# A change to a kernel

A Trainium2 kernel in raw Bass. Each change is traced through the code before it is run; then its result is given, and at the end why.

## The inputs

From the reference program:

~~~python
kernel_name = 'mk_vit_tower_postln_d4_tok_img1024_r4_c03c64'
~~~

The reference program's inputs, by name, type and shape:

~~~text
x: float32 [32, 3, 128, 128]
L0_tok_W: float32 [256, 768]
L0_tok_b: float32 [256]
L0_attn_qkv_w: float32 [768, 256]
L0_attn_q_norm_w: float32 [16]
L0_attn_q_norm_b: float32 [16]
L0_attn_k_norm_w: float32 [16]
L0_attn_k_norm_b: float32 [16]
L0_attn_proj_w: float32 [256, 256]
L0_attn_proj_b: float32 [256]
L0_ffn_norm_scale: float32 [256]
L0_ffn_w_router: float32 [8, 256]
L0_ffn_w_up: float32 [8, 1408, 256]
L0_ffn_w_down: float32 [8, 256, 704]
L1_attn_Wq: float32 [256, 256]
L1_attn_Wk: float32 [256, 256]
L1_attn_Wv: float32 [256, 256]
L1_attn_Wo: float32 [256, 256]
L1_attn_Wbet: float32 [256, 16]
L1_attn_Wf: float32 [256, 16]
L1_attn_norm_w: float32 [256]
L1_ffn_W_r: float32 [256, 256]
L1_ffn_W_k: float32 [256, 256]
L1_ffn_W_v: float32 [256, 256]
L1_ffn_mu_r: float32 [256]
L1_ffn_mu_k: float32 [256]
L2_attn_w_qkv: float32 [768, 256]
L2_attn_w_out: float32 [256, 256]
L2_ffn_controller: float32 [256, 16, 4]
L2_ffn_f1: float32 [256, 16, 4, 64]
L2_ffn_f2: float32 [16, 4, 64, 256]
L2_ffn_bias: float32 [16, 4, 64]
L3_attn_W: float32 [256, 256]
L3_attn_b: float32 [256]
L3_ffn_weight_int8: int8 [256, 256]
L3_ffn_weight_scale: float32 [256, 1]
L3_ffn_bias: float32 [256]
~~~

## The kernel

This version passes the check below. Parts that the changes do not touch are left out, as marked.

~~~python
from contextlib import ExitStack
import concourse.bass as bass
from concourse import mybir
ALU = mybir.AluOpType
ACT = mybir.ActivationFunctionType
AX = mybir.AxisListType
F32 = mybir.dt.float32
BF16 = mybir.dt.bfloat16
I32 = mybir.dt.int32
U32 = mybir.dt.uint32
I8 = mybir.dt.int8
P = 128
# ... lines 13 to 20 left out
HD = D // HEADS
# ... lines 22 to 36 left out
CG = 4
MAGIC = 12582912.0
class Tally:
    def __init__(self, eng, sem, turn=0, per=0):
        self.eng, self.sem, self.base, self.n = eng, sem, turn * per, 0
# ... lines 42 to 68 left out
        ins = pe.transpose(out[:, c, :], src[:, c * P:(c + 1) * P], ident)
    return ins
def attention_pe(pe, sem, turn, p, s, B, ident, ident_bf, mask, maskT, stage):
# ... lines 72 to 108 left out
    if stage == "turn_back":
        pe.wait_ge(sem("oT_copied"), v)
        transposes(pe, B[1].rearrange("p (c n) -> p c n", c=HC), s["oT"], ident, HC).then_inc(sem("o_made"), 1)
# ... lines 112 to 116 left out
def attention_act(act, sem, turn, p, s, B, stage, scale):
    v = turn * PAIR + p + 1
    if stage == "copies":
        act.wait_ge(sem("kT_made"), v)
        act.copy(s["kT"].rearrange("p c n -> p (c n)"), B[3]).then_inc(sem("kT_copied"), 1)
        act.wait_ge(sem("qT_made"), v)
        act.copy(s["qT"].rearrange("p c n -> p (c n)"), B[2]).then_inc(sem("qT_copied"), 1)
    if stage == "again":
        act.wait_ge(sem("qmT_made"), v)
        act.copy(s["qT"].rearrange("p c n -> p (c n)"), B[0]).then_inc(sem("qmT_copied"), 1)
# ... lines 127 to 134 left out
    if stage == "oT":
        act.wait_ge(sem("oT_made"), v)
        act.copy(s["oT"], B[0]).then_inc(sem("oT_copied"), 1)
    if stage == "of":
        act.wait_ge(sem("of_made"), v)
        act.copy(s["of"].rearrange("p c n -> p (c n)"), B[2][:, 0:D]).then_inc(sem("of_copied"), 1)
def attention_dve(dve, sem, turn, p, s, B, tally, stage):
# ... lines 142 to 151 left out
    if stage == "divide":
        dve.wait_ge(sem("o_made"), v)
# ... lines 154 to 161 left out
def score_matmuls(pe, S, QT, KT, masks=None):
# ... lines 163 to 176 left out
        ins = pe.transpose(out[:, c * P:(c + 1) * P], probs[:, c * P:(c + 1) * P], ident)
# ... lines 178 to 207 left out
        banks = ctx.enter_context(nc.psum_tensor("banks", [P, 8, 512], F32))
        H = sb("H", [P, T, D])
        ident = sb("ident", [P, P])
# ... lines 211 to 235 left out
def embed_and_first_attention(nc, io, banks, H, ident, minus_half, loaded, scores_all, top, which, xn_rows, fetch_constants, first_constants):
    with ExitStack() as ctx:
        def sb(name, shape, dt=F32):
            return ctx.enter_context(nc.sbuf_tensor(name, shape, dt))
        sem = Sems(nc, ctx, "a")
# ... lines 241 to 279 left out
        S = banks[:, 0:4, :]
# ... lines 281 to 304 left out
        with nc.Block() as block:
# ... lines 306 to 350 left out
            def _(pe):
# ... lines 352 to 428 left out
                def attend(t):
# ... lines 430 to 432 left out
                    weigh_values(pe, O, PT, VB[t % 2]).then_inc(sem("o_made"), 1)
# ... lines 434 to 446 left out
            def _(act):
                def copy_oT(t):
                    act.wait_ge(sem("oT_made"), t + 1)
                    act.copy(oT[:, :, :], halves(OT)).then_inc(sem("oT_copied"), 1)
                def copy_hT(t):
# ... lines 452 to 454 left out
                    act.copy(hT[:, :, :], halves(HTB)).then_inc(sem("hT_copied"), 1)
# ... lines 456 to 471 left out
                def copy_v(t):
# ... lines 473 to 475 left out
                    else:
                        act.wait_ge(sem("o_made"), t - 1)
                    for e in range(2):
                        at = slice(e * TOK, (e + 1) * TOK)
                        ins = act.copy(VB[t % 2][at, :, :, e, 0:HD],
                                       V[at, :].rearrange("p (i c x) -> p i c x", i=2, x=HD))
                    ins.then_inc(sem("v_copied"), 1)
                def copy_xnT(t):
                    act.wait_ge(sem("xnT_made"), t + 1)
                    act.copy(xnT[:, :, :], halves(XNT)).then_inc(sem("xnT_copied"), 1)
                def copy_PT(t):
                    act.wait_ge(sem("PT_made"), t + 1)
                    act.copy(PT[:, 0:4, :].rearrange("p c n -> p (c n)"), PTB[:, 0:4 * P]).then_inc(sem("PT_low"), 1)
# ... lines 489 to 508 left out
            def _(dve):
# ... lines 510 to 567 left out
                def divide(t):
                    dve.wait_ge(sem("o_made"), t + 1)
# ... lines 570 to 636 left out
def expert_layer(nc, ctx, sem, io, banks, ident, const, const_in, scores_all, top, which, gate, xn_rows, token_rows,
# ... lines 638 to 649 left out
    both = sb("both", [P, T, E], BF16)
# ... lines 651 to 786 left out
    def scalar(act):
        def copy_rows(j):
# ... lines 789 to 791 left out
            act.copy(rowsT[j % 2][:, :, :].rearrange("p c n -> p (c n)"), XT).then_inc(sem("rowsT_copied"), 1)
# ... lines 793 to 935 left out
        sem = Sems(nc, ctx, "f")
# ... lines 937 to 987 left out
                    clear(pool)
                    experts["gpsimd"](pool)
                    delta["gpsimd"](pool)
                @block.tensor
                def _(pe):
                    experts["tensor"](pe)
                    delta["tensor"](pe)
                @block.scalar
                def _(act):
                    experts["scalar"](act)
                    delta["scalar"](act)
                @block.vector
                def _(dve):
                    experts["vector"](dve)
                    delta["vector"](dve)
        perm_t = sb("perm_t", [P, T, P])
        sel = sb("sel", [P, DC, ME, T * GPT])
        f1 = [sb(f"f1_{g}", [P, ME // 4, DC, FE]) for g in range(EARLY)]
        f2 = [sb(f"f2_{g}", [2 * FE, ME // 8, D]) for g in range(EARLY)]
        f1.append(arena[:, 0:ME // 4 * DC * FE].rearrange("p (e c f) -> p e c f", c=DC, f=FE))
        f2.append(arena[:, ME // 4 * DC * FE:ME // 4 * DC * FE + ME // 8 * D].rearrange("p (e d) -> p e d", d=D))
        f_in = [sem(f"in{g}") for g in range(4)]
        def fetch_experts(sp):
            for g in range(EARLY):
                sp.dma_start(f1[g][:, :, :, :], io["f1"][g]).then_inc(f_in[g], 16)
                sp.dma_start(f2[g][:, :, :], io["f2"][g]).then_inc(f_in[g], 16)
        def next_o(sp, t):
            sp.wait_ge(sem(f"stored_o{2 * t // (IMAGES // CG)}"), 16)
            load_o(sp, t)
        middle_layers(nc, io, banks, H, ident, ident_bf, minus_half, keep, perm_t, sel, weights, next_o,
                      [sem(f"o_in{p}") for p in range(SLOTS_IN)], fetch_experts)
        last_layers(nc, io, banks, H, ident, ident_bf, minus_half, sel, perm_t, f1, f2, f_in, inter, res_x, spare)
YS = 4
CUTS = (0, 18, 36, 54)
CHUNKS_O = len(CUTS) - 1
LAST = TOK - CUTS[-1]
FOLDED = HD // 2
SUM_PARTS = ((0, 6), (6, 11), (11, HD))
def delta_front_buffers(nc, ctx):
    def sb(name, shape, dt=F32):
        return ctx.enter_context(nc.sbuf_tensor(name, shape, dt))
    ng = IMAGES // CG * TOK
    return {"w": sb("w_delta", [P, DC, 3 * D]), "w_rate": sb("w_rate", [P, DC, 2 * HEADS]), "ys": sb("ys", [P, YS, 2, D]),
            "stats": [sb(f"stats_d{p}", [P, 6]) for p in range(2)], "agg": sb("agg_d", [P, T, 2]),
            "shift": sb("shift_d", [P, T]),
            "xT": [sb(f"xT_d{p}", [P, DC, ng]) for p in range(2)], "made": sb("made", [P, 6, ng]),
            "rate_made": sb("rate_made", [2 * HEADS, ng])}
def delta_chain_buffers(nc, ctx):
    def sb(name, shape, dt=F32):
        return ctx.enter_context(nc.sbuf_tensor(name, shape, dt))
    b = {n: sb(f"chain_{n}", [P, CG, HD, TOK]) for n in "qkvo"}
    b.update({n: sb(n, [P, TOK, CG, HD]) for n in ("ka", "kb", "q_by_time")})
    b["rate"] = sb("rate", [P, CG, 2, TOK])
    b.update({n: sb(n, [P, CG, TOK]) for n in ("n2", "rn", "rn_tmp")})
    b["f"] = sb("f", [P, 2, 2, TOK])
    return b
def delta_layer(nc, sem, io, banks, H, ident, minus_half, token_rows, gate, chains, rates, front, chain, all_sent,
                stored_o, first_loads, prepare):
    IG = IMAGES // CG
    NT = IG * TOK // P
    w, w_rate, rate_made = (front[n] for n in ("w", "w_rate", "rate_made"))
    zeros = front["ys"][:, 0, :, :].rearrange("p k d -> p (k d)")
    stats, agg, shift, xT = (front[n] for n in ("stats", "agg", "shift", "xT"))
    ys = [front["ys"][:, p, :, :] for p in range(YS)]
    made_all = front["made"]
    made = [made_all[:, m, :] for m in range(6)]
    q, k, v, o = (chain[n] for n in "qkvo")
    ka, kb, qt = (chain[n] for n in ("ka", "kb", "q_by_time"))
    rate, n2, rn, tmp, f = (chain[n] for n in ("rate", "n2", "rn", "rn_tmp", "f"))
    states = "p n m -> p (n m)"
    def by_state(ap):
        return ap.rearrange("p (g v k) -> p g v k", g=CG, v=HD)
    Sc = [by_state(xT[i][:, :, :].rearrange(states)) for i in range(2)]
    flat = made_all[:, :, :].rearrange(states)
    n_prod, n_outer = CG * HD * (HD + 1), CG * HD * HD
    prod = flat[:, 0:n_prod].rearrange("p (g v k) -> p g v k", g=CG, v=HD)
    outer = by_state(flat[:, n_prod:n_prod + n_outer])
    squares = w[:, :, :].rearrange("p c n -> p (c n)")[:, 0:HD * CG * CUTS[1]].rearrange("p (d n) -> p d n", d=HD)
    last_squares = flat[:, n_prod + n_outer:n_prod + n_outer + CG * HD * LAST].rearrange("p (g d t) -> p g d t", g=CG, t=LAST)
    products = [by_state(front["ys"][:, 2 * i:2 * i + 2, :, :].rearrange("p n k d -> p (n k d)")) for i in range(2)]
# ... lines 1068 to 1079 stand in the diff
        return banks[:, t % 2, 0:D].rearrange("p (c n) -> p c n", c=DC)
    def rate_bank():
        return banks[0:2 * HEADS, 1, :]
    def ticks(steps, last):
        for tick in range(last):
            for lag, per, count, step in steps:
                if tick >= lag and (tick - lag) % per == 0 and (tick - lag) // per < count:
                    step((tick - lag) // per)
    def store_made(queue, g, m):
        queue.wait_ge(sem(f"made{m}"), g + 1)
        half = m % 2
        queue.dma_start(outs[m // 2][g, half * 8:half * 8 + 8, :, :, :].rearrange("h d b t -> (h d) b t"),
                        made[m][:, :].rearrange("p (b t) -> p b t", t=TOK)).then_inc(sem(f"stored{m}"), 16)
    def load_chain(queue, g, n, dst):
        for m in range(2):
            queue.wait_ge(sem(f"stored{2 * 'qkv'.index(n) + m}"), 16 * g + 16)
        queue.dma_start(dst[:, g, :, :].rearrange("p d t -> p (d t)"), chains[n][g]
                        ).then_inc(sem(f"chain_{n}{g}"), 16)
    def early_loads(sp):
        sp.dma_start(w[:, :, :], io["delta_w"]).then_inc(sem("weights"), 16)
        sp.dma_start(w_rate[:, :, :], io["rate_w"]).then_inc(sem("weights"), 16)
    def sync(sp):
        def load_rows(t):
            sp.dma_start(ys[t % YS][:, :, :], token_rows[0:2 * T * P, :]
                         .rearrange("(k t p) d -> t p k d", k=2, p=P)[t]).then_inc(sem(f"ys{t % YS}"), 16)
        def next_rows(t):
            sp.wait_ge(sem("added"), t + 1)
            load_rows(t + YS)
        def send_keys(g):
            store_made(sp, g, 2)
            store_made(sp, g, 3)
            sp.wait_ge(sem("rate_made"), g + 1)
            for kind in range(2):
                sp.dma_start(rates[g, kind, :, :, :].rearrange("b h t -> h b t"),
                             rate_made[kind * HEADS:(kind + 1) * HEADS, :].rearrange("h (b t) -> h b t", t=TOK)
                             ).then_inc(sem("rate_stored"), 16)
            load_chain(sp, g, "k", k)
            sp.wait_ge(sem("rate_stored"), 32 * g + 32)
            for kind in range(2):
                sp.dma_start(rate[:, g, kind, :], rates[g, kind, :, :, :].rearrange("b h t -> (b h) t")
                             ).then_inc(sem(f"rates{g}"), 16)
        all_sent(sp)
        for t in range(YS):
            load_rows(t)
        for t in range(T - YS):
            next_rows(t)
        for g in range(CG):
            send_keys(g)
        for g in range(CG):
            sp.wait_ge(sem(f"normed_o{g}"), 1)
            sp.dma_start(chains["o"][g], o[:, g, :, :].rearrange("p d t -> p (d t)")).then_inc(stored_o[g], 16)
    def tensor(pe):
        def turn(t):
            if t >= 2:
                pe.wait_ge(sem("xT_copied"), t - 1)
            if t % NT == 1 and t > NT:
                pe.wait_ge(sem("rate_made"), t // NT)
            pe.wait_ge(sem("ln_done"), t + 1)
            transposes(pe, turned_bank(t), H[:, t, :], ident[:, :], DC).then_inc(sem("xT_made"), 1)
        def project(first):
            def step(g):
                pe.wait_ge(sem("xT_copied"), NT * g + NT)
                for m in (first, first + 1):
                    if g:
                        pe.wait_ge(sem(f"made{m}"), g)
                    for c in range(DC):
                        ins = pe.matmul(banks[:, 2 + m, :], w[:, c, m * P:(m + 1) * P], xT[g % 2][:, c, :],
                                        start=(c == 0), stop=(c == 1))
                    ins.then_inc(sem(f"sums{m}"), 1)
            return step
        def project_half(half, pieces):
            at = slice(half * NT // 2 * P, (half + 1) * NT // 2 * P)
            pe.wait_ge(sem("xT_copied"), (half + 1) * NT // 2)
            for m in pieces:
                for c in range(DC):
                    ins = pe.matmul(banks[:, 2 + m, at], w[:, c, m * P:(m + 1) * P], xT[0][:, c, at],
                                    start=(c == 0), stop=(c == 1), skip_group_check=True)
                if half:
                    ins.then_inc(sem(f"sums{m}"), 1)
        def first_half(_):
            project_half(0, (2, 3, 4, 5, 0, 1))
        def second_half(first):
            def step(g):
                if g:
                    project(first)(g)
                else:
                    project_half(1, (first, first + 1))
            return step
        def rate_sums(g):
            for c in range(DC):
                ins = pe.matmul(rate_bank(), w_rate[:, c, :], xT[g % 2][:, c, :], start=(c == 0), stop=(c == 1))
            ins.then_inc(sem("rate_sums"), 1)
        def add_outer(t, h):
            pe.wait_ge(sem(f"faded{h}"), t + 1)
            pe.wait_ge(sem(f"outer_made{h}"), t + 1)
            pe.matmul(S[(t + 1) % 2][:, halves[h], :, :], ident[:, :], outer[:, halves[h], :, :], start=False,
                      stop=True, skip_group_check=True).then_inc(sem(f"state{h}"), 1)
# ... lines 1177 to 1186 stand in the diff
        def sum_squares(n, part):
            if part == 0:
                pe.wait_ge(sem("o_squared"), n + 1)
            for d in range(*SUM_PARTS[part]):
                ins = pe.matmul(o_n2(n), ident[:, :], chunk_squares(n)[:, d, :]
                                .rearrange("p (g t) -> p g t", g=CG), start=(d == 0), stop=(d == HD - 1))
            if part == len(SUM_PARTS) - 1:
                ins.then_inc(sem("o_summed"), 1)
        pe.wait_ge(sem("weights"), 32)
        ticks([(1, 1, T, turn), (3, 1, 1, first_half), (5, 4, CG, second_half(2)), (5, 4, CG, rate_sums),
               (6, 4, CG, second_half(4)), (7, 4, CG, second_half(0))], T + 4)
        pe.wait_ge(sem("zeroed"), 1)
        pe.wait_ge(sem("rate_made"), CG)
        pe.wait_ge(sem("made0"), CG)
        pe.wait_ge(sem("made1"), CG)
        for b in (1, 0):
            for h in range(2):
                ins = pe.matmul(banks[:, 2 * b + h, :], ident[:, :], zeros, start=True, stop=True)
                if b == 0:
                    ins.then_inc(sem(f"state{h}"), 1)
        for t in range(TOK):
            for h in range(2):
                add_outer(t, h)
                if t >= 2:
                    sum_folded(t - 2, h)
            for n in range(CHUNKS_O):
                if 0 <= t - CUTS[n + 1] - 6 < len(SUM_PARTS):
                    sum_squares(n, t - CUTS[n + 1] - 6)
        for h in range(2):
            sum_folded(TOK - 2, h)
    def scalar(act):
        def norm(t):
            act.wait_ge(sem("ln_shift"), t + 1)
            act.activation(H[:, t, :], H[:, t, :], ACT.Identity, bias=shift[:, t:t + 1],
                           scale=agg[:, t, 1:2]).then_inc(sem("ln_done"), 1)
        def copy_xT(t):
            act.wait_ge(sem("xT_made"), t + 1)
            g, i = t // NT, t % NT
            if g >= 2 and i == 0:
                act.wait_ge(sem("sums5"), g - 1)
            act.copy(xT[g % 2][:, :, i * P:(i + 1) * P], turned_bank(t)).then_inc(sem("xT_copied"), 1)
        def made_of(first, func):
            def step(g):
                for m in (first, first + 1):
                    act.wait_ge(sem(f"sums{m}"), g + 1)
                    if g:
                        act.wait_ge(sem(f"stored{m}"), 16 * g)
                    act.activation(made[m][:, :], banks[:, 2 + m, :], func).then_inc(sem(f"made{m}"), 1)
                if first != 2:
                    for m in (first, first + 1):
                        store_made(act, g, m)
            return step
        def rates_of(g):
            act.wait_ge(sem("rate_sums"), g + 1)
            if g:
                act.wait_ge(sem("rate_stored"), 32 * g)
            act.activation(rate_made[:, :], rate_bank(), ACT.Tanh, scale=0.5).then_inc(sem("rate_made"), 1)
        def square_keys(g):
            act.wait_ge(sem(f"chain_k{g}"), 16)
            act.square(o[:, g, :, :], k[:, g, :, :]).then_inc(sem("k_squared"), 1)
        def turn_queries(g):
            act.wait_ge(sem(f"chain_q{g}"), 16)
            act.copy(qt[:, :, g, :].rearrange("p t d -> p d t"), q[:, g, :, :]).then_inc(sem("q_turned"), 1)
        def place_values(t, h):
            return act.copy(prod[:, halves[h], :, HD], v[:, halves[h], :, t])
        def copy_out(n, h):
            if n > 2:
                act.wait_ge(sem("qs_made"), n - 2)
# ... lines 1255 to 1261 stand in the diff
                act.wait_ge(sem("o_summed"), n)
            act.square(chunk_squares(n).rearrange("p d (g t) -> p g d t", g=CG),
                       o[:, :, :, CUTS[n]:CUTS[n + 1]]).then_inc(sem("o_squared"), 1)
        ticks([(0, 1, T, norm), (1, 1, T, copy_xT), (5, 4, CG, made_of(2, ACT.Silu)), (5, 4, CG, rates_of),
               (6, 4, CG, made_of(4, ACT.Copy)), (7, 4, CG, made_of(0, ACT.Silu)), (9, 4, CG, square_keys),
               (12, 4, CG, turn_queries)], T + 9)
        act.preload_act_table_set("natural_log_exp_and_others")
        for g in range(CG):
            act.wait_ge(sem(f"chain_v{g}"), 16)
        for m in range(6):
            act.wait_ge(sem(f"stored{m}"), 16 * CG)
        for h in range(2):
            place_values(0, h).then_inc(sem("values_placed"), 1)
        for t in range(TOK):
            for h in range(2):
                act.wait_ge(sem(f"prod_made{h}"), t + 1)
                if t >= 2:
                    act.wait_ge(sem("state_copied"), 2 * t - 3 + h)
                for g in (2 * h, 2 * h + 1):
                    ins = act.activation(S[(t + 1) % 2][:, g, :, :].rearrange("p v k -> p (v k)"),
                                         S[t % 2][:, g, :, :].rearrange("p v k -> p (v k)"), ACT.Copy,
                                         scale=rate[:, g, 1, t:t + 1])
                if t + 1 < TOK:
                    act.wait_ge(sem(f"u_made{h}"), t + 1)
                    ins = place_values(t + 1, h)
                ins.then_inc(sem(f"faded{h}"), 1)
                if t:
                    copy_out(t, h)
            if t >= 3:
                store_out(t - 3)
            for n in range(CHUNKS_O):
                if t == CUTS[n + 1] + 4:
                    square_out(n)
        store_out(TOK - 3)
        store_out(TOK - 2)
        act.wait_ge(sem("o_made"), TOK - 1)
        act.wait_ge(sem("last_o"), 1)
        act.square(last_squares, o[:, :, :, CUTS[-1]:TOK]).then_inc(sem("last_squared"), 1)
        act.wait_ge(sem("on_x"), 1)
        act.activation(rn[:, :, :], n2[:, :, :], ACT.Ln).then_inc(sem("on_log"), 1)
        act.wait_ge(sem("on_log"), 1)
        act.activation(rn[:, :, :], rn[:, :, :], ACT.Exp, scale=-0.5).then_inc(sem("on_guess"), 1)
        first_loads(act)
    def vector(dve):
        once = Tally(dve, sem("dve_once"))
        def collect(t):
            p, x = t % 2, H[:, t, :]
            dve.wait_ge(sem(f"ys{t % YS}"), 16 * (t // YS) + 16)
            dve.scalar_tensor_tensor(out=x, in0=ys[t % YS][:, 0, :], scalar=gate[:, 0, t:t + 1],
                                     in1=x, op0=ALU.mult, op1=ALU.add).then_inc(sem("half_added"), 1)
            dve.wait_ge(sem("half_added"), t + 1)
            dve.scalar_tensor_tensor(out=x, in0=ys[t % YS][:, 1, :], scalar=gate[:, 1, t:t + 1],
                                     in1=x, op0=ALU.mult, op1=ALU.add).then_inc(sem("added"), 1)
            dve.wait_ge(sem("added"), t + 1)
            dve.bn_stats(stats[p][:, :], x).then_inc(sem("ln_stats"), 1)
            dve.wait_ge(sem("ln_stats"), t + 1)
            dve.bn_aggr(agg[:, t, :], stats[p][:, :]).then_inc(sem("ln_agg"), 1)
            dve.wait_ge(sem("ln_agg"), t + 1)
            dve.tensor_scalar(agg[:, t, 1:2], agg[:, t, 1:2], 0.25e-5, None, ALU.add).then_inc(sem("ln_var"), 1)
        def newton(x, y, z):
            once.mark(dve.tensor_tensor(z, y, y, ALU.mult))
            once.settle()
            once.mark(dve.scalar_tensor_tensor(out=z, in0=z, scalar=-0.5, in1=x, op0=ALU.mult, op1=ALU.mult))
            once.settle()
            once.mark(dve.scalar_tensor_tensor(out=y, in0=z, scalar=1.5, in1=y, op0=ALU.add, op1=ALU.mult))
            once.settle()
        def sum_keys(g):
            dve.wait_ge(sem("k_squared"), g + 1)
            once.mark(dve.tensor_reduce(n2[:, g, :], o[:, g, :, :].rearrange("p d t -> p t d"), AX.X, ALU.add))
            once.settle()
            once.mark(dve.tensor_scalar(n2[:, g, :], n2[:, g, :], 1e-12, None, ALU.add))
            once.settle()
            x, y = n2[:, g, :].bitcast(I32), rn[:, g, :].bitcast(I32)
            once.mark(dve.tensor_scalar(y, x, 1, None, ALU.logical_shift_right))
            once.settle()
            once.mark(dve.tensor_scalar(y, y, -1.0, float(0x5F3759DF), ALU.mult, ALU.add))
            once.settle()
            for _ in range(3):
                newton(n2[:, g, :], rn[:, g, :], tmp[:, g, :])
        def scale_keys(g):
            dve.wait_ge(sem(f"rates{g}"), 32)
            once.mark(dve.tensor_scalar(rate[:, g, 1, :], rate[:, g, 1, :], 0.5, 0.5, ALU.mult, ALU.add))
            once.settle()
            once.mark(dve.scalar_tensor_tensor(out=f[:, 0, g % 2, :], in0=rn[:, g, :], scalar=-1.0, in1=rate[:, g, 1, :],
                                               op0=ALU.mult, op1=ALU.mult))
            once.settle()
            if g >= 2:
                dve.wait_ge(sem("kb_made"), g - 1)
            dve.scalar_tensor_tensor(out=f[:, 1, g % 2, :], in0=rate[:, g, 0, :], scalar=1.0, in1=rn[:, g, :],
                                     op0=ALU.add, op1=ALU.mult).then_inc(sem("kb_scale"), 1)
# ... lines 1352 to 1358 stand in the diff
        for g in range(CG):
            sum_keys(g)
            scale_keys(g)
        once.settle()
        for m in range(6):
            dve.wait_ge(sem(f"stored{m}"), 16 * CG)
        dve.wait_ge(sem("kb_made"), CG)
        dve.wait_ge(sem("q_turned"), CG)
        dve.wait_ge(sem("values_placed"), 2)
        for t in range(TOK):
            for h in range(2):
                at = halves[h]
                dve.wait_ge(sem(f"state{h}"), t + 1)
                dve.tensor_tensor(prod[:, at, :, 0:HD], S[t % 2][:, at, :, :], bcast(ka[:, t, at, :], 2, HD),
                                  ALU.mult).then_inc(sem(f"prod_made{h}"), 1)
                dve.wait_ge(sem(f"prod_made{h}"), t + 1)
                dve.tensor_reduce(u[:, at, :], prod[:, at, :, :], AX.X, ALU.add).then_inc(sem(f"u_made{h}"), 1)
                dve.wait_ge(sem(f"u_made{h}"), t + 1)
                dve.tensor_tensor(outer[:, at, :, :], bcast(kb[:, t, at, :], 2, HD), bcast(u[:, at, :], 3, HD),
                                  ALU.mult).then_inc(sem(f"outer_made{h}"), 1)
        for n in range(CHUNKS_O - 1):
            mean_square(n)
        last = TOK - 1
        for h in range(2):
            dve.wait_ge(sem(f"state{h}"), TOK + 1)
        once.mark(dve.tensor_tensor(prod[:, :, :, 0:HD], S[TOK % 2], bcast(qt[:, last, :, :], 2, HD), ALU.mult))
        once.settle()
        dve.tensor_reduce(o[:, :, :, last], prod[:, :, :, 0:HD], AX.X, ALU.add).then_inc(sem("last_o"), 1)
        mean_square(CHUNKS_O - 1)
        dve.wait_ge(sem("last_squared"), 1)
        ends = n2[:, :, CUTS[-1]:TOK]
        once.mark(dve.tensor_reduce(ends, last_squares.rearrange("p g d t -> p g t d"), AX.X, ALU.add))
        once.settle()
        dve.tensor_scalar(ends, ends, 1.0 / HD, 1e-6, ALU.mult, ALU.add).then_inc(sem("on_x"), 1)
        dve.wait_ge(sem("on_guess"), 1)
        newton(n2[:, :, :], rn[:, :, :], tmp[:, :, :])
        for g in range(CG):
            dve.tensor_tensor(o[:, g, :, :], o[:, g, :, :], bcast(rn[:, g, :], 1, HD), ALU.mult
                              ).then_inc(sem(f"normed_o{g}"), 1)
    def gpsimd(pool):
        def rstd(t):
            pool.wait_ge(sem("ln_var"), t + 1)
            pool.tensor_tensor(agg[:, t, 1:2], agg[:, t, 1:2], minus_half[:, 0:1], ALU.pow
                               ).then_inc(sem("ln_rstd"), 1)
            pool.wait_ge(sem("ln_rstd"), t + 1)
            pool.tensor_scalar(shift[:, t:t + 1], agg[:, t, 0:1], agg[:, t, 1:2], -1.0, ALU.mult, ALU.mult
                               ).then_inc(sem("ln_shift"), 1)
        def scale_keys(g):
            pool.wait_ge(sem("kb_scale"), g + 1)
            pool.tensor_tensor(kb[:, :, g, :].rearrange("p t d -> p d t"), k[:, g, :, :],
                               bcast(f[:, 1, g % 2, :], 1, HD), ALU.mult).then_inc(sem("kb_made"), 1)
        for t in range(T):
            rstd(t)
        pool.memset(zeros, 0.0).then_inc(sem("zeroed"), 1)
        prepare(pool)
        for g in range(CG):
            if g:
                scale_keys(g - 1)
            load_chain(pool, g, "v", v)
            load_chain(pool, g, "q", q)
        scale_keys(CG - 1)
        pool.wait_ge(sem("q_turned"), CG)
        for t in range(TOK - 1):
            pool.wait_ge(sem("state_copied"), 2 * t + 2)
            if t > 1:
                pool.wait_ge(sem("o_folded"), t - 1)
            qs = products[t % 2]
            pool.tensor_tensor(qs[:, :, :, :], Sc[(t + 1) % 2][:, :, :, :], bcast(qt[:, t, :, :], 2, HD),
                               ALU.mult).then_inc(sem("qs_made"), 1)
            pool.wait_ge(sem("qs_made"), t + 1)
            pool.tensor_tensor(qs[:, :, :, 0:FOLDED], qs[:, :, :, 0:FOLDED], qs[:, :, :, FOLDED:2 * FOLDED],
                               ALU.add).then_inc(sem("qs_folded"), 1)
    return {"early_loads": early_loads, "sync": sync, "tensor": tensor, "scalar": scalar, "vector": vector,
            "gpsimd": gpsimd}
ARENA = 4620
def middle_weights(arena):
    sizes = [("delta_o_w", DC * D), ("mix_r_w", DC * D), ("mix_k_w", DC * D), ("mix_v_w", DC * D),
             ("qkv2_w", DC * 3 * D), ("out2_w", DC * D), ("control", DC * P), ("mask_image", KEYS), ("tie", P),
             ("mix_mu", 2 * DC), ("in_quad", 4), ("delta_norm_w", DC), ("parity", 2)]
    views, at = {}, 0
# ... lines 1439 to 1460 left out
def middle_layers(nc, io, banks, H, ident, ident_bf, minus_half, keep, perm_t, sel, weights, next_o, o_in, fetch_more):
    with ExitStack() as ctx:
        def sb(name, shape, dt=F32):
            return ctx.enter_context(nc.sbuf_tensor(name, shape, dt))
        sem = Sems(nc, ctx, "b")
# ... lines 1466 to 1493 left out
        S = banks[:, 0:4, :]
# ... lines 1495 to 1517 left out
        with nc.Block() as block:
# ... lines 1519 to 1548 left out
            def _(pe):
# ... lines 1550 to 1618 left out
                def attend(t):
# ... lines 1620 to 1624 left out
                    weigh_values(pe, O, PT, VB[t % 2]).then_inc(sem("o_made"), 1)
# ... lines 1626 to 1655 left out
            def _(act):
                def copy_x1T(t):
# ... lines 1658 to 1660 left out
                    act.copy(x1T[:, :, :, 1:TOK + 1].rearrange("p c i t -> p (c i) t"),
                             X1T.rearrange("p (c t) -> p c t", t=TOK)).then_inc(sem("x1T_copied"), 1)
                def copy_x2T(t):
# ... lines 1664 to 1666 left out
                    act.copy(x2T[:, :, :], halves(X2T)).then_inc(sem("x2T_copied"), 1)
# ... lines 1668 to 1674 left out
                def copy_x3T(t):
# ... lines 1676 to 1678 left out
                    act.copy(x3T[:, :, :], halves(X3T)).then_inc(sem("x3T_copied"), 1)
# ... lines 1680 to 1682 left out
                def store_selected(t):
                    act.wait_ge(sem("selected"), t + 1)
                    for k in range(2):
                        at = t * GPT + 4 * k
                        ins = act.copy(sel[:, :, :, at:at + 4],
                                       banks[:, 2 + k, :].rearrange("p (c g e) -> p c e g", c=DC, g=4))
                    ins.then_inc(sem("sel_stored"), 1)
                def copy_PT(t):
                    act.wait_ge(sem("PT_made"), t + 1)
                    if t:
                        act.wait_ge(sem("o_made"), t)
                    act.copy(PT[:, 0:4, :].rearrange("p c n -> p (c n)"), PTB[:, 0:4 * P]).then_inc(sem("PT_low"), 1)
                def copy_qk(t):
# ... lines 1696 to 1698 left out
                    act.copy(QT[:, :, :], halves(QKT[:, 0:D]))
# ... lines 1700 to 1704 left out
                def copy_oT(t):
# ... lines 1706 to 1708 left out
                    act.copy(oT[:, :, :], halves(OT)).then_inc(sem("oT_copied"), 1)
                def copy_v(t):
                    act.wait_ge(sem("v_made"), t + 1)
                    if t >= 2:
                        act.wait_ge(sem("o_made"), t - 1)
                    for e in range(2):
                        at = slice(e * TOK, (e + 1) * TOK)
                        ins = act.copy(VB[t % 2][at, :, :, e, 0:HD],
# ... lines 1717 to 1722 left out
            def _(dve):
# ... lines 1724 to 1776 left out
                def copy_PT(t):
                    dve.wait_ge(sem("PT_made"), t + 1)
                    if t:
                        dve.wait_ge(sem("o_made"), t)
# ... lines 1781 to 1793 left out
                def divide(t):
                    dve.wait_ge(sem("o_made"), t + 1)
# ... lines 1796 to 1814 left out
def last_layers(nc, io, banks, H, ident, ident_bf, minus_half, sel, perm_t, f1, f2, f_in, inter, res, spare):
    with ExitStack() as ctx:
        def sb(name, shape, dt=F32):
            return ctx.enter_context(nc.sbuf_tensor(name, shape, dt))
        sem = Sems(nc, ctx, "z")
# ... lines 1820 to 1875 left out
        with nc.Block() as block:
# ... lines 1877 to 2005 left out
            def _(act):
# ... lines 2007 to 2014 left out
                def copy_high(q):
# ... lines 2016 to 2018 left out
                    act.copy(res[q % 3].rearrange("p (j h) d -> p j h d", h=2)[:, :, 1, :],
# ... lines 2020 to 2029 left out
                def copy_xT(t):
# ... lines 2031 to 2034 left out
                    act.copy(segments(xT[t % 2])[:, :, 1:TOK + 1], spread(turned_bank(t))).then_inc(sem("xT_copied"), 1)
# ... lines 2036 to 2045 left out
                def copy_qT(t):
# ... lines 2047 to 2049 left out
                    act.copy(flat(qT[t % 2]), q_bank(t)).then_inc(sem("qT_copied"), 1)
# ... lines 2051 to 2066 left out
                act.copy(w[:, :, :], w8[:, :, :].bitcast(I8)).then_inc(sem("w_ready"), 1)
# ... lines 2068 to 2301 left out
~~~

## The check

Each version is built for the chip and then run in the instruction-level simulator with its race detector on. The run must end, and the outputs must be finite and agree with the reference within bounds. A version can fail by a data race, a semaphore race, a deadlock, NaN or inf, wrong values, a read of memory that it has not written, or a refusal by the build. The simulator fills memory that was never written with NaN and refuses most reads of bytes that still belong to an earlier tile. The race detector takes semaphore waits and drains, with what follows from them, as order. Queue order serves between TensorE's matmuls and transposes, except in the row-tile case below; on another engine it does not order a compute instruction's write after an earlier compute instruction's read, whatever the distance. It also counts as data races, when nothing orders them, two engines on one PSUM bank and 32-partition quadrant, reads included; two matmuls from different row tiles of one tiling mode into one bank and quadrant; and two Pool instructions in which different Q7 cores both read or both write the same 16 partitions, the cores being counted from each operand's start partition. A wait on an engine's compute instruction covers its earlier compute instructions. Most reads of SBUF or PSUM bytes last written under another tensor's name are refused, padding included.

## Change 1, to the kernel above

~~~diff
--- before.py
+++ after.py
@@ -1068,12 +1068,12 @@
     def state(b):
         return banks[:, b:b + 2, :].rearrange("p b (g v k) -> p (b g) v k", v=HD, k=HD)
     S = [state(0), state(2)]
-    o_sum = banks[:, 5, 0:CG * HD].rearrange("p (g v) -> p g v", g=CG)
+    o_sum = [banks[:, b, 0:CG * HD].rearrange("p (g v) -> p g v", g=CG) for b in (5, 7)]
     u = banks[:, 4, 0:CG * HD].rearrange("p (g v) -> p g v", g=CG)
     halves = [slice(2 * h, 2 * h + 2) for h in range(2)]
     outs = [chains[n].rearrange("g (b h) (d t) -> g h d b t", h=HEADS, d=HD) for n in "qkv"]
     def o_n2(n):
-        return banks[:, 6 + n // 2, CG * CUTS[n]:CG * CUTS[n + 1]].rearrange("p (g t) -> p g t", g=CG)
+        return banks[:, 6, CG * CUTS[n]:CG * CUTS[n + 1]].rearrange("p (g t) -> p g t", g=CG)
     def chunk_squares(n):
         return squares[:, :, 0:CG * (CUTS[n + 1] - CUTS[n])]
     def turned_bank(t):
@@ -1177,10 +1177,10 @@
         def sum_folded(t, h):
             if h == 0:
                 pe.wait_ge(sem("qs_folded"), t + 1)
-                if t:
-                    pe.wait_ge(sem("o_made"), t)
+                if t > 1:
+                    pe.wait_ge(sem("o_made"), t - 1)
             for n in range(FOLDED // 2 * h, FOLDED // 2 * (h + 1)):
-                ins = pe.matmul(o_sum, ident[:, :], products[t % 2][:, :, :, n], start=(n == 0),
+                ins = pe.matmul(o_sum[t % 2], ident[:, :], products[t % 2][:, :, :, n], start=(n == 0),
                                 stop=(n == FOLDED - 1))
             if h:
                 ins.then_inc(sem("o_folded"), 1)
@@ -1255,7 +1255,7 @@
             act.copy(Sc[n % 2][:, halves[h], :, :], S[n % 2][:, halves[h], :, :]).then_inc(sem("state_copied"), 1)
         def store_out(t):
             act.wait_ge(sem("o_folded"), t + 1)
-            act.copy(o[:, :, :, t], o_sum).then_inc(sem("o_made"), 1)
+            act.copy(o[:, :, :, t], o_sum[t % 2]).then_inc(sem("o_made"), 1)
         def square_out(n):
             act.wait_ge(sem("o_made"), CUTS[n + 1])
             if n:
@@ -1352,7 +1352,7 @@
             once.mark(dve.tensor_tensor(ka[:, :, g, :].rearrange("p t d -> p d t"), k[:, g, :, :],
                                         bcast(f[:, 0, g % 2, :], 1, HD), ALU.mult))
         def mean_square(n):
-            dve.wait_ge(sem("o_summed"), n + 1)
+            dve.wait_ge(sem("o_summed"), CHUNKS_O)
             once.mark(dve.tensor_scalar(n2[:, :, CUTS[n]:CUTS[n + 1]], o_n2(n), 1.0 / HD, 1e-6, ALU.mult, ALU.add))
         for t in range(T):
             collect(t)
~~~

### Trace

1. Hunks in order.
- `o_sum` becomes a list of two views, banks 5 and 7, columns 0:64 each (CG = 4; HD = 16, from eight heads filling 128 partitions).
- `o_n2(n)` puts all three chunks into bank 6; chunk 2 used to be in bank 7.
- `sum_folded` waits `o_made >= t - 1` only for t > 1, and writes `o_sum[t % 2]`.
- `store_out` reads `o_sum[t % 2]`.
- `mean_square` waits `o_summed >= 3` for every n.

2. Shapes and legality. `CUTS` is (0, 18, 36, 54), so `o_n2` covers columns 0:72, 72:144 and 144:216 of bank 6, disjoint and inside 512. Each `o_sum` view is [128, 4, 16] fp32 in one bank, the same shape as before. The matmul target stays fp32 in one PSUM bank, and ACT may read it. Both uses of `o_sum` in `delta_layer` now index the list. No memory is allocated.

3. Who else holds bank 7? States use banks 0 to 3, `u` uses bank 4, and the projections use `banks[:, 2 + m, :]`, so m = 3, 4, 5 are banks 5, 6, 7. Bank 7 is now first reused at t = 3, when PE runs `sum_folded(1, 0)`; before, it was at t = 60. Could ACT still be reading it for `made[5]`? PE passes `pe.wait_ge(sem("made1"), CG)` before the zero matmuls. On ACT, `made_of(4)` for g = 3 is at tick 6 + 12 = 18 and `made_of(0)` for g = 3 at tick 19. The fourth `made1` increment is therefore on an ACT instruction after the last read of bank 7. ScalarE is strict FIFO and a wait on its compute instruction covers its earlier compute instructions. That wait orders bank 5 and bank 6 too.

4. First trips of `sum_folded`.
- t = 0: waits `qs_folded >= 1`, writes bank 5 with n = 0..3 then 4..7, `start` only at n = 0; `o_folded` = 1.
- t = 1: no `o_made` wait, writes bank 7, `o_folded` = 2. ACT may be in `store_out(0)` on bank 5, a different bank.
- t = 2: waits `o_made >= 1`, the increment of `store_out(0)`, then overwrites bank 5.
- t = 3: waits `o_made >= 2`, so `store_out(1)` has left bank 7.
Middle, t = 30: the wait is 29, which is `store_out(28)`, the previous reader of bank 5. Last, t = 62: the wait is 61, `store_out(60)`, again bank 5. `store_out` runs in ascending t, and one engine raises `o_made` by 1 each time, so no other increments can meet a wait.

5. The reading side. `store_out(t)` waits `o_folded >= t + 1`, raised on the n = 7 matmul of the h = 1 part. PE matmuls complete in program order, so all eight contributions are in. Could PE already be in t + 2, on the same bank? It needs `o_made >= t + 1`, which is this very copy. So neither a stale value nor a bank conflict arises on bank 5 or 7.

6. Does something else lean on the old, stronger wait `o_made >= t`? The product buffers are one candidate. Pool writes `products[t % 2]` after `o_folded >= t - 1`, which is the finish of `sum_folded(t - 2)`, independent of `o_made`. The matmul reads `products[t % 2]` after `qs_folded >= t + 1`. The column of `o` is another: `square_out` has its own wait `o_made >= CUTS[n + 1]`, that is 18, 36, 54. The `squares` buffer is guarded by `o_summed >= n`. `Sc` and `S` are guarded by `qs_made`, `state_copied`, `faded` and `prod_made`. None passes through the relaxed wait.

7. Accumulation bits. Between the h = 0 and h = 1 parts of a fold, PE issues `add_outer(t, 1)` into banks 0 to 3, where `start=False` cannot clear anything. `sum_squares` comes after both h parts, so it never falls inside a fold group. It runs at t = 24, 25, 26 for n = 0, at 42, 43, 44 for n = 1 and at 60, 61, 62 for n = 2. Its group stays open across ticks, but in bank 6. A fold's `start` at t = 61 clears bits of bank 5 or 7 only. Had chunk 2 stayed in bank 7, the odd fold's start would have cleared the bits of its partial sum; the `o_n2` change removes that overlap.

8. Chunk 2 in bank 6: does its `start` harm chunks 0 and 1? Their groups ended at t = 26 and t = 44. The Trainium skill's PSUM page says that a first matmul clears bits over the bank and not data, and that the unwritten bytes remain readable. Neither closed chunk is accumulated into again, so the values stay. Chunk 0 is likewise read after chunk 1's start in the passing kernel, since `mean_square` stands after the DVE token loop.

9. Could DVE read chunk 0 while PE writes chunk 2 in the same bank? With a wait of 1 that would be possible, since only DVE's `outer` of t = 63 precedes it and no wait on the chunk 2 matmuls lies on that path. The new wait `o_summed >= CHUNKS_O` is 3, raised by the last part of n = 2 at t = 62. No PE write to bank 6 follows in this function. All three reads are therefore separate from PE, and ACT touches bank 6 only for `made[4]`, long before.

10. Can that stronger wait stall? `o_summed` = 3 needs `o_squared >= 3`, from ACT's `square_out(2)` at t = 58. ACT has then issued `store_out(55)`, so `o_made` reaches 56, above 54. It waits `o_summed >= 2`, given by PE at t = 44. PE at t = 62 needs DVE's `outer_made` for t = 62 and nothing later from DVE. DVE enters `mean_square` after its token loop, with its t = 63 work done, so it holds back nobody.

11. PE and ACT at the end. PE t = 63 runs `sum_folded(61)`, waiting `o_made >= 60`, which ACT gives with `store_out(59)` at its t = 62. After the loop `sum_folded(62)` waits for 61, given by ACT's `store_out(60)` at t = 63. That ACT step needs `o_folded >= 61`, from `sum_folded(60)` at PE t = 62. The chain moves forward, and each relaxed wait is weaker than before.

12. Weighing. No fault was found. The riskiest new access is the odd fold in bank 7 at t = 3. Its first write is closed by `pe.wait_ge(sem("made1"), CG)`, and the reuse by `pe.wait_ge(sem("o_made"), t - 1)`. Next is the shared bank 6, closed by `dve.wait_ge(sem("o_summed"), CHUNKS_O)`. The forecast is that the version passes.

Verdict before the run: it passes the check (chance of passing: 95 in 100).

### Result

The version passed the check. It also gave the right result on a Trainium2 chip.

## Why change 1 passed

A near version failed with a data race:

~~~text
PsumBankConflict: PSUM bank conflict (core 0): DVE READ(banks) and the earlier PE WRITE(banks) both use PSUM bank 6, partitions 0-31, and nothing orders them: the earlier instruction is PE instruction #3123 and engine DVE is only synchronized with PE instructions through #3114.
Prior Instruction I-7749 :  PE Matmult out=[dt.float32@banks_set+3216:[[4096, 128], [1, 72]]] in=[dt.float32@w_delta_set+1080:[[1536, 128], [1, 72]], dt.float32@ident_set:[[128, 128], [1, 128]]] start_tensor_calc=False stop_tensor_calc=True tile_size=(128, 128) tile_position=(0, 0)  update:S[m_o_summed]++1
[cut]
~~~

From that version to this one:

~~~diff
--- before.py
+++ after.py
@@ -1353,5 +1353,5 @@
                                         bcast(f[:, 0, g % 2, :], 1, HD), ALU.mult))
         def mean_square(n):
-            dve.wait_ge(sem("o_summed"), n + 1)
+            dve.wait_ge(sem("o_summed"), CHUNKS_O)
             once.mark(dve.tensor_scalar(n2[:, :, CUTS[n]:CUTS[n + 1]], o_n2(n), 1.0 / HD, 1e-6, ALU.mult, ALU.add))
         for t in range(T):
~~~

The tightest place is bank 6. `o_n2` now puts all three chunks there, so DVE may read chunk 0 or 1 only after PE has finished chunk 2. `dve.wait_ge(sem("o_summed"), CHUNKS_O)` ensures this: the third increment sits on the last chunk 2 matmul, and matmuls complete in program order.

The near version waited `n + 1`. DVE's last token had waited `state1 >= 64`, met by `add_outer(62, 1)`. After that matmul PE still issues four for `sum_folded(60, 1)` and five for d = 11 to 15 of chunk 2. That is nine, exactly the distance from #3114 to #3123. The message's write starts at 3216 = 6 × 512 + 144, chunk 2, with operand offset 1080 = 15 × 72, so d = 15. The DVE reader is likely `mean_square(0)`; the message does not print it.

Before the change chunk 2 was in bank 7, and chunk 1 ended at t = 44, which the state waits covered.

The deciding rule is that two engines on one bank and quadrant must be ordered, even at different columns. The message and the Trainium skill's PSUM page both give it. The alternating folds in banks 5 and 7 are held by `o_made >= t - 1`, and bank 7's first use by `made1`.

The trace in hindsight. The forecast was right. Step 9 decided it, with step 7 for the accumulation bits. Step 9 has one false statement: "no wait on the chunk 2 matmuls lies on that path". DVE's `state1 >= 64` already covers chunk 2's d = 0 to 10, issued at t = 60 and 61; only d = 11 to 15, at t = 62, were uncovered. The conclusion stands. The other numbers recount correctly. The pass settles the doubts over bank 7's first reuse, the weaker `o_made` wait and a stall on the stronger wait. Step 2 uses HD = 16 and steps 9 to 11 use TOK = 64, and both rest on left-out lines; HD = 16 agrees with the message's 1080 = 15 × 72, and TOK = 64 with the distance of nine.

To carry over. When a change moves one more accumulation group into a PSUM bank, check every other engine's read of any part of that bank against the last matmul of the new group, and count which matmuls the reader's earlier waits really cover.
